# A change to a kernel

A Trainium2 kernel in raw Bass. Each change is traced through the code before it is run; then its result is given, and at the end why.

## The inputs

The reference program's inputs, by name, type and shape:

~~~text
L0_attn_hidden_states: float32 [2, 1024, 512]
L0_attn_W_in: float32 [512, 4640]
L0_attn_b_in: float32 [4640]
L0_attn_conv_w: float32 [2560, 4]
L0_attn_conv_b: float32 [2560]
L0_attn_A_log: float32 [32]
L0_attn_D_param: float32 [32]
L0_attn_dt_bias: float32 [32]
L0_attn_norm_w: float32 [2048]
L0_attn_W_out: float32 [2048, 512]
L0_attn_b_out: float32 [512]
L0_attn_mup_vector: float32 [4640]
L0_ffn_gate_w: float32 [8, 512]
L0_ffn_expert_w: float32 [8, 512, 512]
L0_ffn_expert_b: float32 [8, 512]
~~~

## The kernel

This version passes the check below. Parts that the changes do not touch are left out, as marked.

~~~python
from contextlib import ExitStack
import concourse.bass as bass
from concourse import mybir
# ... lines 4 to 9 stand in the diff
ACT = mybir.ActivationFunctionType
AX_X = mybir.AxisListType.X
ds = bass.ds
D = 512
KD = D // P
TOKENS = 2 * 1024
NT = TOKENS // P
QT = 4
NQ = NT // QT
BLK = QT * P
NE = 8
MAX_SLOT_TILES = 2 * NT + NE - 1
U = 3
SLOT_LOOPS = MAX_SLOT_TILES // U
assert SLOT_LOOPS * U == MAX_SLOT_TILES
NH, HD, NG, NS = 32, 64, 8, 32
GH = NH // NG
D_SSM = NH * HD
GC = D_SSM // NG
CT = GC // P
# ... lines 30 to 35 left out
EPS = 1e-5
IN_TILES = 5
BC, XA, XB, ZA, ZB = range(IN_TILES)
# ... lines 39 to 48 left out
class Steps:
    def __init__(self, engine, sem):
        self.engine, self.sem, self.n, self.turn = engine, sem, 0, None
    def did(self, ins):
        ins.then_inc(self.sem, 1)
        self.n += 1
        return self.value()
    def value(self):
        return self.n if self.turn is None else self.turn + self.n
    def wait(self, value=None):
        self.engine.wait_ge(self.sem, self.value() if value is None else value)
    def then(self, ins):
        self.did(ins)
        self.wait()
    def enter(self, i, first, per):
        self.turn, self.start, self.per = (i - first) * per, self.n, per
    def leave(self, turns):
        assert self.n - self.start == self.per, (self.n - self.start, self.per)
        self.n, self.turn = self.start + turns * self.per, None
def build(nc, hidden, w_in, b_in, conv_w, conv_b, a_log, d_param, dt_bias, norm_w, w_out, b_out,
          mup, gate_w, expert_w, expert_b, out):
    ctx = ExitStack()
    with ctx:
        def sb(name, shape, dt=F32):
            return ctx.enter_context(nc.sbuf_tensor(name, shape, dt))
        def sem(name):
# ... lines 75 to 81 stand in the diff
        banks = [ctx.enter_context(nc.psum_tensor(f"bank{i}", [P, 512], F32)) for i in range(8)]
        xres = sb("xres", [P, NT, D])
        ident = sb("ident", [P, P])
        ones = sb("ones", [P, P])
# ... lines 86 to 108 stand in the diff
            def __init__(self, n):
# ... lines 110 to 119 stand in the diff
                self.logits_done = sem(f"{n}_logits_done")
                self.best_ready = sem(f"{n}_best_ready")
# ... lines 122 to 130 stand in the diff
                self.y_ready = sem(f"{n}_y_ready")
                self.picked = sem(f"{n}_picked")
                self.stored = sem(f"{n}_stored")
                self.xg_in = [sem(f"{n}_xg_in{u}") for u in range(U)]
                self.y_out = [sem(f"{n}_y_out{u}") for u in range(U)]
                self.y_in = [sem(f"{n}_y_in{i}") for i in range(QT)]
# ... lines 137 to 151 stand in the diff
                self.best_at = sb("best_at", [P, NT, 8], U32)
                self.pick = sb("pick", [P, 2, NT])
                self.one_hot = sb("one_hot", [P, 2, NT, NE])
                self.sent = sb("sent", [P, NT, NE])
                self.rank = sb("rank", [P, NT, NE])
                self.counts = sb("counts", [P, NE, NT])
                self.offsets = sb("offsets", [P, NE, NT])
                self.total = sb("total", [P, 4, NE])
                self.total_i = sb("total_i", [P, 2, NE], I32)
                self.bounds = sb("bounds", [P, 1 + NE])
                self.slot_f = sb("slot_f", [P, 2, NT])
                self.slot_i = sb("slot_i", [P, 2, NT], U32)
# ... lines 164 to 167 left out
        mixes = [Mix("mix1"), Mix("mix2")]
        mid = Norm("mid")
# ... lines 170 to 175 left out
        w_dt_hi, w_dt_split, b_out_added = sem("w_dt_hi"), sem("w_dt_split"), sem("b_out_added")
# ... lines 177 to 184 left out
        decay_ready, tok_ready = sem("decay_ready"), sem("tok_ready")
        weights_ready = sem("weights_ready")
        chunk_done, state_ready = sem("chunk_done"), sem("state_ready")
# ... lines 188 to 242 stand in the diff
                    sp.dma_start(out_rows[:, q * QT:(q + 1) * QT, :], xres[:, q * QT:(q + 1) * QT, :]).then_inc(m.stored, 16)
# ... lines 244 to 272 stand in the diff
                pe.wait_ge(m.xg_ready, i * U + u + 1)
                for k in range(KD):
                    last = nc.tensor.transpose(turn_bank[u][:, k * P:(k + 1) * P], m.xg[:, u, k * P:(k + 1) * P], ident[:])
                last.then_inc(m.turned, 1)
            def expert(i, u):
                pe.wait_ge(m.xg_ready, U + i * U + u + 1)
                pe.wait_ge(m.y_ready, i * U + u + 1)
                e = pe.value_load(m.emap_i[0:1, ds(i * U + u, 1)], min_val=0, max_val=(NE - 1) * D)
                for k in range(KD):
# ... lines 282 to 284 left out
            pe.sem_inc(m.turned, U)
            pe.sem_inc(m.product_done, U)
            turn_slots(0, 0)
            pe.wait_ge(m.map_ready, 1)
            if m is mixes[0]:
                pe.wait_ge(experts_in, 16 * NE)
            else:
                pe.wait_ge(experts_again, 16 * NE)
            with pe.Fori(0, SLOT_LOOPS - 1) as i:
                for u in range(U):
                    turn_slots(i + (u + 1) // U, (u + 1) % U)
                    expert(i, u)
            n = SLOT_LOOPS - 1
            for u in range(U):
                if u < U - 1:
                    turn_slots(n, u + 1)
# ... lines 301 to 310 stand in the diff
            with act.Fori(0, SLOT_LOOPS) as i:
                for u in range(U):
                    act.wait_ge(m.turned, U + i * U + u + 1)
# ... lines 314 to 349 stand in the diff
            for t in range(NT):
                st.did(nc.vector.max_index(m.best_at[:, t, :], m.best[:, t, :], m.logits[:, t, :]))
            nc.vector.tensor_tensor(m.gate_e[:, 0, :], m.best[:, :, 1], m.best[:, :, 0], ALU.subtract).then_inc(m.best_ready, 1)
            st.wait()
            st.then(nc.vector.tensor_copy(m.pick[:, :, :].rearrange("p j t -> p t j"), m.best_at[:, :, 0:2]))
            for j in range(2):
                st.did(nc.vector.tensor_tensor(m.one_hot[:, j, :, :], iota_e[:, None, :].to_broadcast([P, NT, NE]),
                                               m.pick[:, j, :, None].to_broadcast([P, NT, NE]), ALU.is_equal))
            st.wait()
            nc.vector.tensor_tensor(m.sent[:], m.one_hot[:, 0, :, :], m.one_hot[:, 1, :, :], ALU.add).then_inc(m.sent_ready, 1)
# ... lines 360 to 374 left out
            for e in range(NE):
                st.did(nc.vector.tensor_tensor_scan(m.offsets[:, e, :], m.counts[:, e, :], m.zeros[:, 0:NT], m.bounds[:, e:e + 1],
                                                    ALU.add, ALU.add))
            st.wait()
            st.then(nc.vector.tensor_tensor(m.offsets[:], m.offsets[:], m.counts[:], ALU.subtract))
            st.then(nc.vector.tensor_tensor(m.rank[:], m.rank[:], m.offsets[:, :, :].rearrange("p e t -> p t e"), ALU.add))
            for j in range(2):
                st.did(nc.vector.tensor_tensor(m.one_hot[:, j, :, :], m.one_hot[:, j, :, :], m.rank[:], ALU.mult))
            st.wait()
# ... lines 384 to 394 stand in the diff
            dve.wait_ge(m.map_ready, 1)
            dve.wait_ge(bias_in, 16 if m is mixes[0] else 32)
            with dve.Fori(0, SLOT_LOOPS) as i:
                for u in range(U):
                    dve.wait_ge(m.product_done, U + i * U + u + 1)
                    dve.wait_ge(m.y_out[u], i * 16 + 16)
                    e = dve.value_load(m.emap_i[0:1, ds(i * U + u, 1)], min_val=0, max_val=(NE - 1) * D)
                    nc.vector.tensor_tensor(m.y_sb[:, u, :], [banks[4], banks[5], banks[6]][u][:], m.eb[:, ds(e, D)], ALU.add
                                            ).then_inc(m.y_ready, 1)
        def pick_pool(pool, m, t):
            i, q = t % QT, t // QT
            if t == 0:
                for u in range(U):
                    pool.wait_ge(m.y_out[u], 16 * SLOT_LOOPS + 16)
            if q:
                pool.wait_ge(m.picked, t - QT + 1)
            for j in range(2):
                nc.gpsimd.indirect_dma_start(m.y_pick[:, i, j, :], None, slots_out[:, :],
                                             bass.IndirectOffsetOnAxis(m.slot_i[:, j, t:t + 1], 0)).then_inc(m.y_in[i], 16)
        def pick_vector(dve, st, m, q, i):
            row = xres[:, ds(q * QT + i, 1), :].rearrange("p a d -> p (a d)")
            dve.wait_ge(m.y_in[i], q * 32 + 32)
            st.then(nc.vector.scalar_tensor_tensor(row, m.y_pick[:, i, 0, :], m.gates[:, 0, ds(q * QT + i, 1)], row, ALU.mult, ALU.add))
            nc.vector.scalar_tensor_tensor(row, m.y_pick[:, i, 1, :], m.gates[:, 1, ds(q * QT + i, 1)], row, ALU.mult, ALU.add
                                           ).then_inc(m.picked, 1)
# ... lines 420 to 430 left out
        @block1.sync
        def _(sp):
            for q in range(NQ):
# ... lines 434 to 443 stand in the diff
            mix_sync(sp, mixes[0], False)
        @block1.scalar
        def _(act):
            def rows(dst, src):
                act.dma_start(dst, src).then_inc(rows_in, 16)
            r = NG * CT
# ... lines 450 to 462 left out
            act.dma_start(m.eb[:], expert_b.rearrange("e d -> (e d)").partition_broadcast(P)).then_inc(bias_in, 16)
            mix_scalar(act, mixes[0])
        @block1.gpsimd
        def _(pool):
            nc.gpsimd.memset(ones[:], 1.0).then_inc(s_pool, 1)
            nc.gpsimd.memset(le_half[:], 0.5).then_inc(s_pool, 1)
            pool.wait_ge(s_pool, 2)
            def mask(dst, src, op, row, col):
                nc.gpsimd.affine_select(out=dst[:], in_=src[:], pattern=[[col, P]], compare_op=op, fill=0.0, base=0,
                                        channel_multiplier=row).then_inc(s_pool, 1)
            mask(ident, ones, ALU.is_equal, 1, -1)
            mask(le, ones, ALU.is_ge, -1, 1)
            mask(le_half, le_half, ALU.is_ge, -1, 1)
            nc.gpsimd.iota(iota_e[:], pattern=[[1, NE]], base=0, channel_multiplier=0, allow_small_or_imprecise_dtypes=True
                           ).then_inc(s_pool, 1)
# ... lines 478 to 492 stand in the diff
                st.did(nc.vector.memset(heads_own[h * NS:(h + 1) * NS, h:h + 1], 1.0))
            dve.wait_ge(rows_in, 16 * 20)
            nc.vector.tensor_copy(rows_a[96:96 + NG * CT, :].rearrange("r (h c) -> r h c", h=2),
                                  d_rows[96:96 + NG * CT, :, None].to_broadcast([NG * CT, 2, HD])).then_inc(d_wide, 1)
            dve.wait_ge(gate_T, 1)
            nc.vector.tensor_copy(gw_T[:], banks[0][:, 0:KD * NE].rearrange("p (k e) -> p k e", k=KD)).then_inc(gate_ready, 1)
            dve.wait_ge(params_T, 1)
            r = NG * CT
# ... lines 501 to 512 left out
            st.wait()
            st.did(nc.vector.tensor_tensor(par[:, P_BX, :], col(0), par[:, P_MX, :], ALU.mult))
            st.did(nc.vector.tensor_tensor(par[:, P_BZ, :], col(1), par[:, P_MZ, :], ALU.mult))
            st.did(nc.vector.tensor_tensor(parb[:, Q_B, :], parb[:, Q_B, :], parb[:, Q_M, :], ALU.mult))
            last = TAPS - 1
            st.did(nc.vector.tensor_tensor(par[:, P_LM, :], par[:, P_TAP + last, :], par[:, P_MX, :], ALU.mult))
            st.did(nc.vector.tensor_tensor(parb[:, Q_LM, :], parb[:, Q_TAP + last, :], parb[:, Q_M, :], ALU.mult))
            st.wait()
            st.did(nc.vector.tensor_tensor(par[:, P_LB, :], par[:, P_TAP + last, :], par[:, P_BX, :], ALU.mult))
            st.then(nc.vector.tensor_tensor(parb[:, Q_LB, :], parb[:, Q_TAP + last, :], parb[:, Q_B, :], ALU.mult))
            st.did(nc.vector.tensor_tensor(par[:, P_LB, :], par[:, P_LB, :], par[:, P_CB, :], ALU.add))
# ... lines 524 to 536 stand in the diff
            pe.wait_ge(masks_made, 1)
            pe.wait_ge(gate_in, 16)
            for k in range(KD):
                last = nc.tensor.transpose(banks[0][:, k * NE:(k + 1) * NE], rows_gate[0:NE, k * P:(k + 1) * P], ident[0:NE, 0:NE])
            last.then_inc(gate_T, 1)
            pe.wait_ge(d_wide, 1)
            r = NG * CT
            nc.tensor.transpose(banks[1][:, 0:7 * r], rows_a[0:7 * r, :], ident[0:7 * r, 0:7 * r])
# ... lines 545 to 560 left out
        def sb(name, shape, dt=F32):
            return phase.enter_context(nc.sbuf_tensor(name, shape, dt))
        HI, LO = range(2)
        xn = [sb(f"xn_{p}", [P, KD, TOKENS], F32R) for p in ("hi", "lo")]
# ... lines 565 to 578 left out
        x_c = sb("x_c", [P, 2, CT, BLK])
# ... lines 580 to 582 left out
        z_c = sb("z_c", [P, 2, CT, BLK])
# ... lines 584 to 592 left out
        state = sb("state", [P, GC])
        state_in = sb("state_in", [P, GC])
        dt_blk = sb("dt_blk", [P, 2, QT * GH])
# ... lines 596 to 602 stand in the diff
        sp_a, sp_d = z_c[:, 0, 0, :], z_c[:, 0, 1, :]
        sp_b, sp_c = th_z[:, 0, :], th_z[:, 1, :]
        class At:
# ... lines 606 to 640 left out
        def chunk_start(pe, b, c):
# ... lines 642 to 660 left out
            nc.tensor.transpose(banks[3][:, P + GC:P + GC + NS], bc_c[0:NS, b.par, t], ident[0:NS, 0:NS]).then_inc(turn_done, 1)
# ... lines 662 to 728 left out
        def take_in(act, b, i):
            act.wait_ge(in_done, b.count(IN_TILES, i + 1))
            src = banks[(b.k * IN_TILES + i) % 2]
            if i in (ZA, ZB):
# ... lines 733 to 737 left out
                act.sem_inc(waited, 1)
# ... lines 739 to 755 left out
            act.sem_inc(waited, 1)
            nc.scalar.copy(raw[:, 0:PAD], raw[:, BLK:BLK + PAD] if b.half else no_steps[:]).then_inc(last_kept, 1)
            nc.scalar.activation(conv, src[:], ACT.Identity, bias=ol, scale=sl)
            act.wait_ge(last_kept, b.count(3, i + 1))
            act.sem_inc(waited, 1)
# ... lines 761 to 772 left out
        def repeat_da(act, b, c):
            if not (b.first and c < 2):
                act.wait_ge(turn_done, b.count(QT, c - 1))
            act.sem_inc(waited, 1)
            where = ds(b.grp * (NT * GH) + (b.tb * QT + c) * GH, GH)
# ... lines 778 to 792 left out
        def take_y(act, b):
# ... lines 794 to 796 left out
            nc.scalar.copy(y_part[HI][:], x_c[:, b.par, :, :]).then_inc(y_hi_made, 1)
            nc.scalar.activation(z_c[:, b.par, :, :], x_c[:, b.par, :, :], ACT.Square).then_inc(sq_ready, 1)
        def split_wo_hi(act, b):
# ... lines 800 to 802 left out
            act.sem_inc(waited, 1)
# ... lines 804 to 835 left out
        def split_wo_lo(dve, b):
            dve.wait_ge(wo_hi_made, b.in_group(1, 1))
            dve.sem_inc(waited, 1)
# ... lines 839 to 842 left out
        def split_y_lo(dve, b):
            dve.wait_ge(y_hi_made, b.count(1, 1))
            nc.vector.tensor_tensor(y_part[LO][:], x_c[:, b.par, :, :], y_part[HI][:].bitcast(F32), ALU.subtract).then_inc(y_split, 1)
        def convolve(dve, st, b, i):
# ... lines 847 to 854 left out
            for k in range(PAD):
                ins = nc.vector.scalar_tensor_tensor(dst, src[:, k:k + BLK], w[k], dst, ALU.mult, ALU.add)
# ... lines 857 to 859 left out
        def silu(dve, b, i):
            dve.wait_ge(tanh_done, b.count(3, i + 1))
            v = bc_c[:, b.par, :] if i == BC else x_c[:, b.par, i - XA, :]
            nc.vector.scalar_tensor_tensor(v, th_x[:], 1.0, v, ALU.add, ALU.mult).then_inc(silu_done, 1)
        def gate_z(dve, b):
            dve.wait_ge(in_taken, b.count(IN_TILES, IN_TILES))
            nc.vector.scalar_tensor_tensor(z_c[:, b.par, :, :], th_z[:], 1.0, z_c[:, b.par, :, :], ALU.add, ALU.mult).then_inc(z_done, 1)
# ... lines 867 to 876 left out
        def mean_square(dve):
            nc.vector.tensor_scalar(v_grp[:], banks[4][:, P + GC:P + GC + QT], 0.25 / GC, EPS, ALU.mult, ALU.add).then_inc(v_ready, 1)
        def chunk_state(dve, st, b, c):
# ... lines 880 to 883 left out
            if fresh:
                ins = nc.vector.tensor_tensor(state[:, :].rearrange("p (h c) -> p h c", h=GH), banks[4][:, P:P + GC].rearrange("p (h c) -> p h c", h=GH),
                     heads_own[:, :, None].to_broadcast([P, GH, HD]), ALU.mult)
            else:
                st.then(nc.vector.tensor_tensor(state_in[:, :].rearrange("p (h c) -> p h c", h=GH), banks[4][:, P:P + GC].rearrange("p (h c) -> p h c", h=GH),
                     heads_own[:, :, None].to_broadcast([P, GH, HD]), ALU.mult))
                ins = nc.vector.scalar_tensor_tensor(state[:], state[:], e_cum[:, c % 2, P - 1:P], state_in[:], ALU.mult, ALU.add)
            ins.then_inc(state_ready, 1)
        def add_out(dve, b, i):
            dve.wait_ge(out_done, b.count(QT, i + 1))
            if i == 0:
                dve.wait_ge(rs_ready, b.count(1, 1))
            row = xres[:, b.tb * QT + i, :]
            nc.vector.scalar_tensor_tensor(row, banks[7][:], rs_grp[:, i:i + 1], row, ALU.mult, ALU.add).then_inc(out_added, 1)
        def finish_y(dve, st, b):
# ... lines 899 to 901 left out
            st.wait()
            dve.wait_ge(z_done, b.count(1, 1))
            nc.vector.tensor_tensor(x_c[:, b.par, :, :], x_c[:, b.par, :, :], z_c[:, b.par, :, :], ALU.mult).then_inc(y_ready, 1)
# ... lines 905 to 924 left out
        def pool_dt(pool, b):
            if not b.before(2):
                pool.wait_ge(weights_ready, b.plus(-1).count(QT))
            pool.sem_inc(waited, 1)
            nc.gpsimd.tensor_copy(dt_blk[:, b.par, :], dt_all[:, ds(b.grp * (NT * GH) + b.tb * QT * GH, QT * GH)]
                                  ).then_inc(dt_blk_made, 1)
        def pool_segments(pool, b, c):
            if not (b.first and c < 2):
                pool.wait_ge(seg_done, b.count(QT, c - 1))
            pool.sem_inc(waited, 1)
            where = ds(b.grp * (NT * GH) + (b.tb * QT + c) * GH, GH)
            nc.gpsimd.tensor_tensor(r_seg[:, c % 2, :, :, :], da[:, :, where].bitcast(F32)[:, :, :, None].to_broadcast([P, 2, GH, P]),
                                    le[:, None, None, :].to_broadcast([P, 2, GH, P]), ALU.mult).then_inc(r_made, 1)
        def pool_decays(pool, st, b, c):
# ... lines 939 to 946 left out
            st.wait()
            last = nc.gpsimd.tensor_tensor(b_dec[:], x_tok[:, None, GC:GC + NS].to_broadcast([P, GH, NS]),
                                           w_dec[:, :, None].to_broadcast([P, GH, NS]), ALU.mult)
# ... lines 950 to 952 left out
        def pool_block(pool, st, b):
            for c in range(QT):
                pool_decays(pool, st, b, c)
                nx = b.plus((c + 2) // QT)
                if not (b.last and c >= 2):
# ... lines 958 to 964 stand in the diff
            for i in range(IN_TILES):
                if i >= 2:
                    sp.wait_ge(w_split, g * IN_TILES + (i - 1))
                elif not isinstance(g, int):
                    sp.wait_ge(wo_split, g)
                if not isinstance(g, int):
                    sp.sem_inc(waited, 1)
                if i == BC:
                    sp.dma_start(w_raw[:, 0, :, 0:NS], w_in_rows[:, :, ds(g * NS + B0, NS)]).then_inc(w_loaded[i], 16)
                    sp.dma_start(w_raw[:, 0, :, NS:2 * NS], w_in_rows[:, :, ds(g * NS + C0, NS)]).then_inc(w_loaded[i], 16)
                else:
                    base = X0 + (i - XA) * P if i in (XA, XB) else (i - ZA) * P
                    sp.dma_start(w_raw[:, i % 2, :, :], w_in_rows[:, :, ds(g * GC + base, P)]).then_inc(w_loaded[i], 16)
            sp.wait_ge(w_split, g * IN_TILES + IN_TILES)
            if not isinstance(g, int):
                sp.sem_inc(waited, 1)
            sp.dma_start(wo_raw, w_out_rows[ds(g, 1), :, :, :].rearrange("a p c n -> p (a c) n")).then_inc(wo_loaded, 16)
# ... lines 982 to 984 left out
        def _(sp):
            sp.dma_start(w_dt_raw, w_in_rows[:, :, DT0:DT0 + NH]).then_inc(dtw_in, 16)
            sp.dma_start(b_out_all[:], b_out.partition_broadcast(P)).then_inc(dtw_in, 16)
            for n, v in enumerate((b_in[DT0:DT0 + NH], mup[DT0:DT0 + NH], dt_bias, a_log)):
                sp.dma_start(dt_vec[:, n, :], v.partition_broadcast(P)).then_inc(dtw_in, 16)
            load_group(sp, 0)
            with sp.Fori(1, NG) as g:
                load_group(sp, g)
        @block2.scalar
# ... lines 994 to 1005 stand in the diff
            act.wait_ge(soft_in, 1)
            nc.scalar.activation(dt_vec[:, 0, :], dt_vec[:, 3, :], ACT.Exp).then_inc(a_exp, 1)
            nc.scalar.activation(sp_c, sp_b, ACT.Exp, scale=-1.0).then_inc(soft_exp, 1)
            act.wait_ge(soft_exp, 1)
            nc.scalar.activation(sp_b, sp_c, ACT.Ln, bias=1.0).then_inc(soft_ln, 1)
# ... lines 1011 to 1017 stand in the diff
            take_in(act, b, XB)
            repeat_c(act, b)
# ... lines 1020 to 1034 left out
        def _(dve):
            st = Steps(dve, s_mix)
            st.did(nc.vector.memset(no_steps[:], 0.0))
            st.did(nc.vector.tensor_scalar(gt_r[:], le[:], -1.0, 1.0, ALU.mult, ALU.add))
# ... lines 1039 to 1055 stand in the diff
            def by_head(v):
                return v.rearrange("p (g h) -> p g h", g=NG)[:, :, None, :].to_broadcast([P, NG, NT, GH])
            def wide(v):
# ... lines 1059 to 1061 left out
            st.then(nc.vector.tensor_tensor(wide(sp_a), banks[4][:].rearrange("p (t g h) -> p g t h", t=NT, g=NG),
                                            by_head(dt_vec[:, 0, :]), ALU.add))
            st.then(nc.vector.tensor_tensor(wide(sp_a), wide(sp_a), by_head(dt_vec[:, 1, :]), ALU.mult))
# ... lines 1065 to 1080 left out
            nc.vector.tensor_tensor(da[:, LO, :], sp_b, da[:, HI, :].bitcast(F32), ALU.subtract).then_inc(dt_ready, 1)
# ... lines 1082 to 1087 left out
            with dve.Fori(0, NG - 1) as g:
# ... lines 1089 to 1091 left out
                st.leave(NG - 1)
# ... lines 1093 to 1097 left out
            mean_square(dve)
            for i in range(QT):
                add_out(dve, b, i)
# ... lines 1101 to 1112 stand in the diff
            pool_dt(pool, b)
            pool_segments(pool, b, 0)
            pool_segments(pool, b, 1)
            pool_block(pool, st, b)
            with pool.Fori(0, NG - 1) as g:
                st.enter(g, 0, POOL_STEPS_PER_GROUP)
                for k in range(1, NQ + 1):
                    pool_block(pool, st, At(g, k))
                st.leave(NG - 1)
# ... lines 1122 to 1135 stand in the diff
                                                    w_dt[pw][:, k, :], start=(k == 0 and n == 0), stop=(k == KD - 1 and n == 2))
# ... lines 1137 to 1148 stand in the diff
            b = At(0, 0)
            for i in range(IN_TILES):
                in_tile(pe, b, i)
            tensor_block(pe, b)
            with pe.Fori(0, NG - 1) as g:
# ... lines 1154 to 1169 left out
        def _(sp):
            for e in range(NE):
                sp.dma_start(mixes[1].ew[:, e * KD * D:(e + 1) * KD * D].rearrange("p (k o) -> p k o", k=KD),
                             expert_w[e].rearrange("(k p) o -> p k o", p=P)).then_inc(experts_again, 16)
            sp.dma_start(mixes[1].eb[:], expert_b.rearrange("e d -> (e d)").partition_broadcast(P)).then_inc(bias_in, 16)
            mix_sync(sp, mixes[1], True)
        @block3.scalar
        def _(act):
# ... lines 1178 to 1191 stand in the diff
                    pick_vector(dve, st, mixes[1], q, i)
                st.leave(NQ)
        @block3.tensor
        def _(pe):
            mix_tensor(pe, mixes[1])
# ... lines 1197 to 1216 left out
~~~

## The check

Each version is built for the chip and then run in the instruction-level simulator with its race detector on. The run must end, and the outputs must be finite and agree with the reference within bounds. A version can fail by a data race, a semaphore race, a deadlock, NaN or inf, wrong values, a read of memory that it has not written, or a refusal by the build. The simulator fills memory that was never written with NaN and refuses most reads of bytes that still belong to an earlier tile.

## Change 1, to the kernel above

~~~diff
--- before.py
+++ after.py
@@ -4,6 +4,7 @@
 P = 128
 F32 = mybir.dt.float32
 F32R = mybir.dt.float32r
+F16 = mybir.dt.float16
 I32 = mybir.dt.int32
 U32 = mybir.dt.uint32
 ALU = mybir.AluOpType
@@ -75,7 +76,7 @@
             return ctx.enter_context(nc.semaphore(name))
         x_rows = hidden.rearrange("b l d -> (b l) d").rearrange("(t p) d -> p t d", p=P)
         out_rows = out.rearrange("b l d -> (b l) d").rearrange("(t p) d -> p t d", p=P)
-        slots_in = nc.dram_tensor("slots_in", [MAX_SLOT_TILES * P, D], F32)
+        xn_rows = nc.dram_tensor("xn_rows", [TOKENS, D], F32)
         slots_out = nc.dram_tensor("slots_out", [MAX_SLOT_TILES * P, D], F32)
         w_in_rows = w_in.rearrange("(k p) n -> p k n", p=P)
         w_out_rows = w_out.rearrange("(g c p) n -> g p c n", c=CT, p=P)
@@ -86,23 +87,26 @@
         le = sb("le", [P, P])
         le_half = sb("le_half", [P, P])
         heads_own = sb("heads_own", [P, GH])
-        minus_half = sb("minus_half", [P, QT])
+        minus_half = sb("minus_half", [P, NT])
         gw_T = sb("gw_T", [P, KD, NE])
         iota_e = sb("iota_e", [P, NE])
         tile_start = sb("tile_start", [P, MAX_SLOT_TILES])
         par = sb("par", [P, NPAR, NG * CT])
         parb = sb("parb", [P, NPARB, NG])
+        iota_p = sb("iota_p", [P, P])
+        token_id = sb("token_id", [P, NT])
         stats = sb("stats", [P, QT, 6])
         mean_var = sb("mean_var", [P, QT, 2])
-        var_eps = sb("var_eps", [P, QT])
-        rstd = sb("rstd", [P, QT])
+        mean = sb("mean", [P, NT])
+        var_eps = sb("var_eps", [P, NT])
+        rstd = sb("rstd", [P, NT])
         s_dve, s_pool, a_exp = sem("dve_step"), sem("pool_step"), sem("a_exp")
         waited = sem("waited")
         s_mix, s_last = sem("dve_mixer_step"), sem("dve_last_step")
         x_in = [sem(f"x_in{q}") for q in range(NQ)]
-        gate_in, experts_in, bias_in, zeros_out = sem("gate_in"), sem("experts_in"), sem("bias_in"), sem("zeros_out")
+        gate_in, experts_in, bias_in = sem("gate_in"), sem("experts_in"), sem("bias_in")
         rows_in, dtw_in = sem("rows_in"), sem("dtw_in")
-        masks_made, zeros_made = sem("masks_made"), sem("zeros_made")
+        masks_made = sem("masks_made")
         d_wide, params_T, params_made, gate_T, gate_ready = (
             sem("d_wide"), sem("params_T"), sem("params_made"), sem("gate_T"), sem("gate_ready"))
         class Norm:
@@ -110,10 +114,10 @@
                 self.var_ready = sem(f"{n}_var_ready")
                 self.rstd_ready = sem(f"{n}_rstd_ready")
                 self.xn_ready = sem(f"{n}_xn_ready")
-                self.kept = sem(f"{n}_xn_kept")
                 self.turned = sem(f"{n}_xn_turned")
                 self.xt_ready = sem(f"{n}_xt_ready")
                 self.xt_used = sem(f"{n}_xt_used")
+                self.stored = [sem(f"{n}_xn_stored{h}") for h in range(2)]
         class Mix:
             def __init__(self, n):
                 self.name, self.norm = n, Norm(n)
@@ -122,9 +126,10 @@
                 self.gate_exp = sem(f"{n}_gate_exp")
                 self.sent_ready = sem(f"{n}_sent_ready")
                 self.ranks_done = sem(f"{n}_ranks_done")
-                self.slots_ready = sem(f"{n}_slots_ready")
                 self.map_ready = sem(f"{n}_map_ready")
-                self.scattered = sem(f"{n}_scattered")
+                self.hot_ready = sem(f"{n}_hot_ready")
+                self.table_done = sem(f"{n}_table_done")
+                self.table_ready = sem(f"{n}_table_ready")
                 self.turned = sem(f"{n}_turned")
                 self.xg_ready = sem(f"{n}_xg_ready")
                 self.product_done = sem(f"{n}_product_done")
@@ -137,15 +142,21 @@
             def allocate(self, stack):
                 def sb(name, shape, dt=F32):
                     return stack.enter_context(nc.sbuf_tensor(f"{self.name}_{name}", shape, dt))
-                self.xn_tok = sb("xn_tok", [P, NT, D])
                 self.ew = sb("ew", [P, NE * KD * D])
                 self.eb = sb("eb", [P, NE * D])
-                self.xg = self.norm.xn_now = sb("xn_now", [P, QT, D])
-                self.xt = self.norm.xt = sb("xt", [P, 2, KD, P])
+                self.xn = sb("xn", [P, 2, QT, D])
+                self.norm.slots = [self.xn[:, n // QT, n % QT, :] for n in range(2 * QT)]
+                self.xt = sb("xt", [P, QT, KD, P])
+                self.xg = sb("xg", [P, U, D])
+                self.hot_low = sb("hot_low", [P, 2 * NT, P], F16)
+                self.hot_high = sb("hot_high", [P, 2 * NT, MAX_SLOT_TILES], F16)
+                self.slot_part_i = sb("slot_part_i", [P, 2, 2, NT], U32)
+                self.slot_part = sb("slot_part", [P, 2, 2, NT])
+                self.table = sb("table", [P, MAX_SLOT_TILES], U32)
                 self.xg_T = sb("xg_T", [P, U, KD, P])
                 self.y_sb = sb("y_sb", [P, U, D])
                 self.y_pick = sb("y_pick", [P, QT, 2, D])
-                self.zeros = sb("zeros", [P, D])
+                self.zeros = sb("zeros", [P, NT])
                 self.lt = sb("lt", [P, P])
                 self.logits = sb("logits", [P, NT, NE])
                 self.best = sb("best", [P, NT, 8])
@@ -188,55 +199,55 @@
         z_done, y_ready, sq_ready = sem("z_done"), sem("y_ready"), sem("sq_ready")
         v_ready, rs_ready = sem("v_ready"), sem("rs_ready")
         out_done, out_added = sem("out_done"), sem("out_added")
-        def norm_vector(dve, st, nm, q, tile_ready):
+        def norm_stats(dve, st, nm, q):
             for i in range(QT):
-                tile_ready(i)
-                dve.sem_inc(waited, 1)
                 st.did(nc.vector.bn_stats(stats[:, i, :], xres[:, ds(q * QT + i, 1), :].rearrange("p a d -> p (a d)")))
             st.wait()
             dve.sem_inc(waited, 1)
             for i in range(QT):
                 st.did(nc.vector.bn_aggr(mean_var[:, i, :], stats[:, i, :]))
             st.wait()
-            nc.vector.tensor_scalar(var_eps[:], mean_var[:, :, 1], EPS, None, ALU.add).then_inc(nm.var_ready, 1)
+            dve.sem_inc(waited, 1)
+            st.then(nc.vector.tensor_copy(mean[:, ds(q * QT, QT)], mean_var[:, :, 0]))
+            dve.sem_inc(waited, 1)
+            nc.vector.tensor_scalar(var_eps[:, ds(q * QT, QT)], mean_var[:, :, 1], EPS, None, ALU.add
+                                    ).then_inc(nm.var_ready, 1)
+        def norm_apply(dve, nm, q):
             dve.wait_ge(nm.rstd_ready, q + 1)
             for i in range(QT):
-                dve.wait_ge(nm.turned, q * QT + i + 1)
-                dve.wait_ge(nm.kept, q * QT + i + 1)
-                nc.vector.tensor_scalar(nm.xn_now[:, i, :], xres[:, ds(q * QT + i, 1), :].rearrange("p a d -> p (a d)"),
-                                        mean_var[:, i, 0:1], rstd[:, i:i + 1], ALU.subtract, ALU.mult
-                                        ).then_inc(nm.xn_ready, 1)
-        def norm_pool_rstd(pool, nm, q):
+                t = q * QT + i
+                if t >= 2 * QT:
+                    dve.wait_ge(nm.turned, t - 2 * QT + 1)
+                    if nm is not mid:
+                        dve.wait_ge(nm.stored[q % 2], 16)
+                nc.vector.tensor_scalar(nm.slots[t % (2 * QT)], xres[:, t, :], mean[:, t:t + 1], rstd[:, t:t + 1],
+                                        ALU.subtract, ALU.mult).then_inc(nm.xn_ready, 1)
+        def norm_rstd(pool, nm, q):
             pool.wait_ge(nm.var_ready, q + 1)
-            nc.gpsimd.tensor_tensor(rstd[:], var_eps[:], minus_half[:], ALU.pow).then_inc(nm.rstd_ready, 1)
-        def norm_turn(pe, nm, q, i):
-            pe.wait_ge(nm.xn_ready, q * QT + i + 1)
-            pe.wait_ge(nm.xt_ready, q * QT + i + 1)
+            nc.gpsimd.tensor_tensor(rstd[:, q * QT:(q + 1) * QT], var_eps[:, q * QT:(q + 1) * QT], minus_half[:, 0:QT], ALU.pow
+                                    ).then_inc(nm.rstd_ready, 1)
+        def norm_turn(pe, nm, t):
+            pe.wait_ge(nm.xn_ready, t + 1)
+            if t >= QT:
+                if nm is mid:
+                    pe.wait_ge(nm.xt_used, t - QT + 1)
+                else:
+                    pe.wait_ge(nm.xt_ready, t - QT + 1)
             for k in range(KD):
-                last = nc.tensor.transpose(banks[i % 2][:, k * P:(k + 1) * P], nm.xn_now[:, i, k * P:(k + 1) * P], ident[:])
+                last = nc.tensor.transpose(banks[t % QT][:, k * P:(k + 1) * P], nm.slots[t % (2 * QT)][:, k * P:(k + 1) * P], ident[:])
             last.then_inc(nm.turned, 1)
-        def norm_copy(act, nm, q, i):
-            act.wait_ge(nm.turned, QT + q * QT + i + 1)
-            act.wait_ge(nm.xt_used, q * QT + i + 1)
-            return nc.scalar.copy(nm.xt[:, i % 2, :, :].rearrange("p k t -> p (k t)"), banks[i % 2][:])
         def mix_sync(sp, m, last):
-            def load(i, u):
-                sp.wait_ge(m.turned, i * U + u + 1)
-                sp.dma_start(m.xg[:, u, :], slots_in[ds((i * U + u) * P, P), :]).then_inc(m.xg_in[u], 16)
+            nm = m.norm
+            for q in range(NQ):
+                sp.wait_ge(nm.xn_ready, (q + 1) * QT)
+                sp.dma_start(xn_rows[q * BLK:(q + 1) * BLK, :].rearrange("(t p) d -> p t d", p=P), m.xn[:, q % 2, :, :]
+                             ).then_inc(nm.stored[q % 2], 16)
             def store(i, u):
                 sp.wait_ge(m.y_ready, U + i * U + u + 1)
                 sp.dma_start(slots_out[ds((i * U + u) * P, P), :], m.y_sb[:, u, :]).then_inc(m.y_out[u], 16)
-            sp.wait_ge(m.scattered, 2 * NT * 16)
-            load(0, 0)
-            load(0, 1)
-            with sp.Fori(0, SLOT_LOOPS - 1) as i:
+            with sp.Fori(0, SLOT_LOOPS) as i:
                 for u in range(U):
-                    load(i + (u + 2) // U, (u + 2) % U)
                     store(i, u)
-            n = SLOT_LOOPS - 1
-            load(n, 2)
-            for u in range(U):
-                store(n, u)
             if last:
                 for q in range(NQ):
                     sp.wait_ge(m.picked, QT * (q + 1))
@@ -244,29 +255,28 @@
                 sp.wait_ge(m.stored, 16 * NQ)
         def mix_tensor(pe, m):
             nm = m.norm
-            def turn(q, i):
-                norm_turn(pe, nm, q, i)
-            def gate(q, i):
-                pe.wait_ge(nm.xt_ready, 2 + q * QT + i + 1)
+            def gate(t):
+                pe.wait_ge(nm.xt_ready, t + 1)
                 for k in range(KD):
-                    last = nc.tensor.matmul(banks[2][:, i * NE:(i + 1) * NE], m.xt[:, i % 2, k, :], gw_T[:, k, :],
+                    last = nc.tensor.matmul(banks[4][:, t * NE:(t + 1) * NE], m.xt[:, t % QT, k, :], gw_T[:, k, :],
                                             start=(k == 0), stop=(k == KD - 1))
                 last.then_inc(nm.xt_used, 1)
-            pe.sem_inc(nm.turned, QT)
-            pe.sem_inc(nm.xt_used, 2)
             pe.wait_ge(masks_made, 1)
             pe.wait_ge(gate_ready, 1)
-            with pe.Fori(0, NQ) as q:
-                pe.wait_ge(m.logits_done, q + 1)
-                turn(q, 0)
-                for i in range(1, QT):
-                    turn(q, i)
-                    gate(q, i - 1)
-                gate(q, QT - 1)
+            for t in range(NT):
+                norm_turn(pe, nm, t)
+                if t:
+                    gate(t - 1)
+            gate(NT - 1)
             pe.wait_ge(m.sent_ready, 1)
             flat = m.sent[:, :, :].rearrange("p t e -> p (t e)")
             nc.tensor.matmul(banks[3][:, 0:P], m.lt[:], flat, start=True, stop=True)
             nc.tensor.matmul(banks[3][:, P:2 * P], ones[:], flat, start=True, stop=True).then_inc(m.ranks_done, 1)
+            for n in range(2 * NT):
+                pe.wait_ge(m.hot_ready, n + 1)
+                last = nc.tensor.matmul(banks[2][:, 0:MAX_SLOT_TILES], m.hot_low[:, n, :], m.hot_high[:, n, :],
+                                        start=(n == 0), stop=(n == 2 * NT - 1))
+            last.then_inc(m.table_done, 1)
             turn_bank, out_bank = [banks[0], banks[1], banks[7]], [banks[4], banks[5], banks[6]]
             def turn_slots(i, u):
                 pe.wait_ge(m.xg_in[u], i * 16 + 16)
@@ -301,10 +311,11 @@
                 expert(n, u)
         def mix_scalar(act, m):
             nm = m.norm
-            act.sem_inc(nm.xt_ready, 2)
-            with act.Fori(0, NQ) as q:
-                for i in range(QT):
-                    norm_copy(act, nm, q, i).then_inc(nm.xt_ready, 1)
+            for t in range(NT):
+                act.wait_ge(nm.turned, t + 1)
+                if t >= QT:
+                    act.wait_ge(nm.xt_used, t - QT + 1)
+                nc.scalar.copy(m.xt[:, t % QT, :, :].rearrange("p k t -> p (k t)"), banks[t % QT][:]).then_inc(nm.xt_ready, 1)
             act.wait_ge(m.best_ready, 1)
             nc.scalar.activation(m.gate_e[:, 1, :], m.gate_e[:, 0, :], ACT.Exp).then_inc(m.gate_exp, 1)
             act.sem_inc(m.xg_ready, U)
@@ -314,36 +325,30 @@
                     act.wait_ge(m.product_done, i * U + u + 1)
                     nc.scalar.copy(m.xg_T[:, u, :, :].rearrange("p k t -> p (k t)"), [banks[0], banks[1], banks[7]][u][:]
                                    ).then_inc(m.xg_ready, 1)
-        def mix_pool(pool, m, first):
+        def mix_pool(pool, m):
+            for q in range(NQ):
+                norm_rstd(pool, m.norm, q)
+            for h in range(2):
+                pool.wait_ge(m.norm.stored[h], 16 * NQ // 2)
+            pool.wait_ge(m.table_ready, 1)
+            for n in range(MAX_SLOT_TILES):
+                pool.wait_ge(m.turned, n + 1)
+                nc.gpsimd.indirect_dma_start(m.xg[:, n % U, :], None, xn_rows[:, :],
+                                             bass.IndirectOffsetOnAxis(m.table[:, n:n + 1], 0)).then_inc(m.xg_in[n % U], 16)
+        def mix_vector(dve, st, m, block_ready):
             nm = m.norm
-            pool.sem_inc(nm.kept, QT)
-            with pool.Fori(0, NQ) as q:
-                norm_pool_rstd(pool, nm, q)
-                for i in range(QT):
-                    pool.wait_ge(nm.xn_ready, q * QT + i + 1)
-                    nc.gpsimd.tensor_copy(m.xn_tok[:, ds(q * QT + i, 1), :].rearrange("p a d -> p (a d)"), nm.xn_now[:, i, :]
-                                          ).then_inc(nm.kept, 1)
-            pool.wait_ge(nm.kept, QT + NT)
-            pool.wait_ge(m.slots_ready, 1)
-            if first:
-                pool.wait_ge(zeros_out, 16 * SLOT_LOOPS)
-            for t in range(NT):
-                for j in range(2):
-                    nc.gpsimd.indirect_dma_start(slots_in[:, :], bass.IndirectOffsetOnAxis(m.slot_i[:, j, t:t + 1], 0),
-                                                 m.xn_tok[:, t, :], None).then_inc(m.scattered, 16)
-        def mix_vector(dve, st, m, tile_ready):
-            nm = m.norm
-            dve.sem_inc(m.logits_done, 1)
             dve.wait_ge(masks_made, 1)
             st.did(nc.vector.tensor_tensor(m.lt[:], le[:], ident[:], ALU.subtract))
-            with dve.Fori(0, NQ) as q:
-                st.enter(q, 0, 2 * QT)
-                norm_vector(dve, st, nm, q, lambda i: tile_ready(q, i))
-                st.leave(NQ)
-                dve.wait_ge(nm.xt_used, 2 + q * QT + QT)
-                nc.vector.tensor_copy(m.logits[:, ds(q * QT, QT), :].rearrange("p t e -> p (t e)"), banks[2][:, 0:QT * NE]
-                                      ).then_inc(m.logits_done, 1)
-            dve.wait_ge(m.logits_done, 1 + NQ)
+            st.did(nc.vector.memset(m.zeros[:], 0.0))
+            block_ready(0)
+            norm_stats(dve, st, nm, 0)
+            for q in range(NQ):
+                if q < NQ - 1:
+                    block_ready(q + 1)
+                    norm_stats(dve, st, nm, q + 1)
+                norm_apply(dve, nm, q)
+            dve.wait_ge(nm.xt_used, NT)
+            st.then(nc.vector.tensor_copy(m.logits[:, :, :].rearrange("p t e -> p (t e)"), banks[4][:, 0:NT * NE]))
             for t in range(NT):
                 st.did(nc.vector.max(m.best[:, t, :], m.logits[:, t, :]))
             st.wait()
@@ -384,11 +389,22 @@
             for j in range(2):
                 st.did(nc.vector.tensor_reduce(m.slot_f[:, j, :], m.one_hot[:, j, :, :], AX_X, ALU.add))
             st.wait()
-            nc.vector.tensor_copy(m.slot_i[:], m.slot_f[:]).then_inc(m.slots_ready, 1)
+            st.then(nc.vector.tensor_copy(m.slot_i[:], m.slot_f[:]))
+            st.did(nc.vector.tensor_scalar(m.slot_part_i[:, 0, :, :], m.slot_i[:], P - 1, None, ALU.bitwise_and))
+            st.did(nc.vector.tensor_scalar(m.slot_part_i[:, 1, :, :], m.slot_i[:], 7, None, ALU.logical_shift_right))
+            st.wait()
+            st.then(nc.vector.tensor_copy(m.slot_part[:], m.slot_part_i[:]))
+            for n in range(2 * NT):
+                j, t = n // NT, n % NT
+                nc.vector.tensor_scalar(m.hot_low[:, n, :], iota_p[:], m.slot_part[:, 0, j, t:t + 1], None, ALU.is_equal)
+                nc.vector.tensor_scalar(m.hot_high[:, n, :], iota_p[:, 0:MAX_SLOT_TILES], m.slot_part[:, 1, j, t:t + 1],
+                                        token_id[:, t:t + 1], ALU.is_equal, ALU.mult).then_inc(m.hot_ready, 1)
             st.then(nc.vector.tensor_scalar(m.emap[:], tile_start[:], m.bounds[:, 1:2], None, ALU.is_ge))
             for e in range(1, NE):
                 st.then(nc.vector.scalar_tensor_tensor(m.emap[:], tile_start[:], m.bounds[:, 1 + e:2 + e], m.emap[:], ALU.is_ge, ALU.add))
             nc.vector.tensor_scalar(m.emap_i[:], m.emap[:], float(NE - 1), float(D), ALU.min, ALU.mult).then_inc(m.map_ready, 1)
+            dve.wait_ge(m.table_done, 1)
+            nc.vector.tensor_copy(m.table[:], banks[2][:, 0:MAX_SLOT_TILES]).then_inc(m.table_ready, 1)
             dve.sem_inc(m.y_ready, U)
             for u in range(U):
                 dve.sem_inc(m.y_out[u], 16)
@@ -434,10 +450,6 @@
                 sp.dma_start(xres[:, q * QT:(q + 1) * QT, :], x_rows[:, q * QT:(q + 1) * QT, :]).then_inc(x_in[q], 16)
                 if q == 0:
                     sp.dma_start(rows_gate[0:NE, :], gate_w).then_inc(gate_in, 16)
-            sp.wait_ge(zeros_made, 1)
-            for n in range(SLOT_LOOPS):
-                sp.dma_start(slots_in[n * U * P:(n + 1) * U * P, :].rearrange("(u p) d -> p u d", p=P),
-                             m.zeros[:, None, :].to_broadcast([P, U, D])).then_inc(zeros_out, 16)
             for e in range(NE):
                 sp.dma_start(m.ew[:, e * KD * D:(e + 1) * KD * D].rearrange("p (k o) -> p k o", k=KD),
                              expert_w[e].rearrange("(k p) o -> p k o", p=P)).then_inc(experts_in, 16)
@@ -478,15 +490,20 @@
             nc.gpsimd.iota(tile_start[:], pattern=[[P, MAX_SLOT_TILES]], base=0, channel_multiplier=0,
                            allow_small_or_imprecise_dtypes=True).then_inc(s_pool, 1)
             nc.gpsimd.memset(minus_half[:], -0.5).then_inc(s_pool, 1)
-            pool.wait_ge(s_pool, 8)
+            nc.gpsimd.iota(iota_p[:], pattern=[[1, P]], base=0, channel_multiplier=0, allow_small_or_imprecise_dtypes=True
+                           ).then_inc(s_pool, 1)
+            nc.gpsimd.iota(token_id[:], pattern=[[P, NT]], base=0, channel_multiplier=1, allow_small_or_imprecise_dtypes=True
+                           ).then_inc(s_pool, 1)
+            pool.wait_ge(s_pool, 10)
             pool.sem_inc(masks_made, 1)
-            mix_pool(pool, mixes[0], True)
+            mix_pool(pool, mixes[0])
             for t in range(NT):
                 pick_pool(pool, mixes[0], t)
+            for q in range(NQ):
+                norm_rstd(pool, mid, q)
         @block1.vector
         def _(dve):
             st = Steps(dve, s_dve)
-            nc.vector.memset(m.zeros[:], 0.0).then_inc(zeros_made, 1)
             st.did(nc.vector.memset(heads_own[:], 0.0))
             st.wait()
             for h in range(GH):
@@ -524,13 +541,14 @@
             st.did(nc.vector.tensor_tensor(parb[:, Q_LB, :], parb[:, Q_LB, :], parb[:, Q_CB, :], ALU.add))
             st.wait()
             nc.vector.tensor_scalar(par[:, P_HBZ, :], par[:, P_BZ, :], 0.5, None, ALU.mult).then_inc(params_made, 1)
-            for q in range(NQ):
-                dve.wait_ge(x_in[q], 16)
-            mix_vector(dve, st, mixes[0], lambda q, i: None)
+            mix_vector(dve, st, mixes[0], lambda q: dve.wait_ge(x_in[q], 16))
             with dve.Fori(0, NQ) as q:
-                st.enter(q, 0, QT)
+                st.enter(q, 0, 3 * QT + 1)
                 for i in range(QT):
                     pick_vector(dve, st, mixes[0], q, i)
+                dve.wait_ge(mixes[0].picked, q * QT + QT)
+                dve.sem_inc(waited, 1)
+                norm_stats(dve, st, mid, q)
                 st.leave(NQ)
         @block1.tensor
         def _(pe):
@@ -596,7 +614,7 @@
         v_grp = sb("v_grp", [P, QT])
         rs_grp = sb("rs_grp", [P, QT])
         w_dt = [sb(f"w_dt_{p}", [P, KD, NH], F32R) for p in ("hi", "lo")]
-        mid.xn_now = z_c[:, :, :, :].rearrange("p a j t -> p (a j) t")
+        mid.slots = [buf[:, n // CT, n % CT, :] for buf in (z_c, x_c) for n in range(2 * CT)]
         b_out_all = th_x
         w_dt_raw = wts[:, :, 0:NH]
         dt_vec = decay[:, :, 0:NH]
@@ -958,7 +976,7 @@
                     pool_segments(pool, nx, (c + 2) % QT)
                 if c == 0 and not b.first:
                     pool.wait_ge(v_ready, b.count(1))
-                    nc.gpsimd.tensor_tensor(rs_grp[:], v_grp[:], minus_half[:], ALU.pow).then_inc(rs_ready, 1)
+                    nc.gpsimd.tensor_tensor(rs_grp[:], v_grp[:], minus_half[:, 0:QT], ALU.pow).then_inc(rs_ready, 1)
                 if c == 2 and not b.last:
                     pool_dt(pool, nx)
         def load_group(sp, g):
@@ -994,12 +1012,10 @@
         def _(act):
             act.wait_ge(dtw_in, 16 * 6)
             nc.scalar.copy(w_dt[HI][:], w_dt_raw).then_inc(w_dt_hi, 1)
-            with act.Fori(0, NQ) as q:
-                for i in range(QT):
-                    act.wait_ge(mid.turned, QT + q * QT + i + 1)
-                    act.sem_inc(waited, 1)
-                    nc.scalar.copy(xn[HI][:, :, ds((q * QT + i) * P, P)], banks[i][:].rearrange("p (k t) -> p k t", k=KD)
-                                   ).then_inc(mid.xt_ready, 1)
+            for t in range(NT):
+                act.wait_ge(mid.turned, t + 1)
+                nc.scalar.copy(xn[HI][:, :, t * P:(t + 1) * P], banks[t % QT][:].rearrange("p (k t) -> p k t", k=KD)
+                               ).then_inc(mid.xt_ready, 1)
             b = At(0, 0)
             for i in (BC, XA):
                 split_w_hi(act, b, i)
@@ -1011,7 +1027,6 @@
             for i in (XB, ZA, ZB):
                 split_w_hi(act, b, i)
             act.wait_ge(b_out_added, NT)
-            act.wait_ge(mid.turned, QT + NT)
             take_in(act, b, BC)
             take_in(act, b, XA)
             tanh_conv(act, b, BC)
@@ -1039,17 +1054,17 @@
             st.did(nc.vector.tensor_copy(le_r[:], le[:]))
             dve.wait_ge(w_dt_hi, 1)
             nc.vector.tensor_tensor(w_dt[LO][:], w_dt_raw, w_dt[HI][:].bitcast(F32), ALU.subtract).then_inc(w_dt_split, 1)
-            dve.sem_inc(mid.kept, QT)
-            with dve.Fori(0, NQ) as q:
-                st.enter(q, 0, 2 * QT)
-                norm_vector(dve, st, mid, q, lambda i: None)
-                for i in range(QT):
-                    dve.wait_ge(mid.xt_ready, q * QT + i + 1)
-                    dve.sem_inc(waited, 1)
-                    where = ds((q * QT + i) * P, P)
-                    nc.vector.tensor_tensor(xn[LO][:, :, where], banks[i][:].rearrange("p (k t) -> p k t", k=KD),
-                                            xn[HI][:, :, where].bitcast(F32), ALU.subtract).then_inc(mid.kept, 1)
-                st.leave(NQ)
+            def norm_lo(q):
+                for t in range(q * QT, (q + 1) * QT):
+                    dve.wait_ge(mid.xt_ready, t + 1)
+                    where = slice(t * P, (t + 1) * P)
+                    nc.vector.tensor_tensor(xn[LO][:, :, where], banks[t % QT][:].rearrange("p (k t) -> p k t", k=KD),
+                                            xn[HI][:, :, where].bitcast(F32), ALU.subtract).then_inc(mid.xt_used, 1)
+            for q in range(NQ):
+                norm_apply(dve, mid, q)
+                if q:
+                    norm_lo(q - 1)
+            norm_lo(NQ - 1)
             b = At(0, 0)
             for i in (BC, XA):
                 split_w_lo(dve, b, i)
@@ -1101,12 +1116,9 @@
         @block2.gpsimd
         def _(pool):
             pool.wait_ge(dtw_in, 16 * 6)
-            for q in range(NQ):
-                norm_pool_rstd(pool, mid, q)
-                for i in range(QT):
-                    pool.wait_ge(mid.xn_ready, q * QT + i + 1)
-                    row = xres[:, q * QT + i, :]
-                    nc.gpsimd.tensor_tensor(row, row, b_out_all[:], ALU.add).then_inc(b_out_added, 1)
+            for t in range(NT):
+                pool.wait_ge(mid.xn_ready, t + 1)
+                nc.gpsimd.tensor_tensor(xres[:, t, :], xres[:, t, :], b_out_all[:], ALU.add).then_inc(b_out_added, 1)
             st = Steps(pool, pool_step)
             pool.wait_ge(dt_ready, 1)
             b = At(0, 0)
@@ -1122,14 +1134,12 @@
             for k in range(1, NQ):
                 pool_block(pool, st, At(NG - 1, k))
             pool.wait_ge(v_ready, BLOCKS)
-            nc.gpsimd.tensor_tensor(rs_grp[:], v_grp[:], minus_half[:], ALU.pow).then_inc(rs_ready, 1)
+            nc.gpsimd.tensor_tensor(rs_grp[:], v_grp[:], minus_half[:, 0:QT], ALU.pow).then_inc(rs_ready, 1)
         @block2.tensor
         def _(pe):
-            pe.sem_inc(mid.turned, QT)
             def dt_products(q):
-                for i in range(QT):
-                    t = q * QT + i
-                    pe.wait_ge(mid.kept, QT + t + 1)
+                for t in range(q * QT, (q + 1) * QT):
+                    pe.wait_ge(mid.xt_used, t + 1)
                     for k in range(KD):
                         for n, (px, pw) in enumerate(((HI, HI), (HI, LO), (LO, HI))):
                             last = nc.tensor.matmul(banks[4][:, t * NH:(t + 1) * NH], xn[px][:, k, t * P:(t + 1) * P],
@@ -1137,12 +1147,8 @@
                 return last
             pe.wait_ge(w_dt_split, 1)
             for q in range(NQ):
-                for i in range(QT):
-                    pe.wait_ge(mid.xn_ready, q * QT + i + 1)
-                    pe.wait_ge(mid.kept, q * QT + i + 1)
-                    for k in range(KD):
-                        last = nc.tensor.transpose(banks[i][:, k * P:(k + 1) * P], mid.xn_now[:, i, k * P:(k + 1) * P], ident[:])
-                    last.then_inc(mid.turned, 1)
+                for t in range(q * QT, (q + 1) * QT):
+                    norm_turn(pe, mid, t)
                 if q:
                     dt_products(q - 1)
             dt_products(NQ - 1).then_inc(dt_done, 1)
@@ -1178,14 +1184,13 @@
             mix_scalar(act, mixes[1])
         @block3.gpsimd
         def _(pool):
-            mix_pool(pool, mixes[1], False)
+            mix_pool(pool, mixes[1])
             for t in range(NT):
                 pick_pool(pool, mixes[1], t)
         @block3.vector
         def _(dve):
             st = Steps(dve, s_last)
-            st.did(nc.vector.memset(mixes[1].zeros[:, 0:NT], 0.0))
-            mix_vector(dve, st, mixes[1], lambda q, i: None)
+            mix_vector(dve, st, mixes[1], lambda q: None)
             with dve.Fori(0, NQ) as q:
                 st.enter(q, 0, QT)
                 for i in range(QT):
~~~

### Trace

1. Hunks in order.
- Header: `F16`. DRAM `slots_in` becomes `xn_rows` [2048, 512].
- Globals: `minus_half`, `var_eps`, `rstd` widen to NT=16; `mean`, `iota_p`, `token_id` are new. `zeros_out`, `zeros_made` go.
- Norm: `kept` out, `stored[2]` in. Mix: `slots_ready`, `scattered` out; `hot_ready`, `table_done`, `table_ready` in.
- allocate: `xn_tok` and the shared `xg`/`xn_now` out; `xn`, 4-deep `xt`, own `xg`, `hot_*`, `slot_part*`, `table` in.
- norm helpers: stats, apply, rstd and turn split; banks 0-3.
- mix_sync, mix_tensor, mix_scalar, mix_pool, mix_vector: normalised rows are stored; an inverse table is made in bank 2; rows are gathered. Logits move to bank 4.
- Block 1: zero stores out, two iotas in, mid statistics moved here. Block 2: `mid.slots` in `z_c` and `x_c`, new mid pipeline. Block 3: call signatures.

2. Space. Removed per Mix: 32 KiB + 8 + 4 + 2 = 46 KiB per partition. Added: `xn` 16384, `xt` 8192, `xg` 6144, `hot_low` 32·128·2 = 8192, `hot_high` 32·39·2 = 2496, the rest 256+256+156+64. That is about 41 KiB, so the Mix phases shrink. Globals grow by under 1 KiB. The phase-2 total cannot be formed from printed lines. Per Norm and Mix the semaphores change by -2-3-4+6+6 = +3; the total is not printed either.

3. Statistics. `norm_stats` issues 4 `bn_stats`, waits, 4 `bn_aggr`, waits, copies `mean` and waits, then `var_eps`. Can `bn_aggr` of q+1 overwrite `mean_var` while `var_eps` of q still reads it? Four later `bn_stats` and `st.wait()` on the same engine lie between; the Trainium skill's PSUM page calls the VectorE queue strict FIFO. An ordered pipeline with a wait on a later instruction closes it. In block 1's loop the count per turn is 4 from `st.then` in `pick_vector`, plus 4+4+1: 13 = `3 * QT + 1`, so `leave` holds. The rows just picked are read after `dve.wait_ge(mixes[0].picked, q * QT + QT)`; `picked` rises once per row, so 4, 8, 12, 16 are exact.

4. rstd. Pool waits `var_ready` q+1 and writes columns 4q..4q+3; `norm_apply` waits `rstd_ready` q+1. For mid, Pool runs `norm_rstd` after all picks are issued, and DVE's pick loop waits for nothing from it beyond the picks. No cycle. The mid overwrite of `rstd` follows `mid.var_ready`, issued by DVE long after its mix1 reads.

5. Mix norm pipeline by hand. t=0: DVE writes slot 0; PE turns into bank 0; ACT waits `turned` 1, copies to xt 0. t=4: PE waits `xt_ready` 1 before bank 0 again; ACT waits `xt_used` 1 before xt 0 again. gate(0) comes after turn 1, so turn 4 and copy 4 both have their suppliers behind them. t=8: DVE waits `turned` 1 and `stored[0]` 16. t=15: `turned` 8, `stored[1]` 16. SP stores q=0 after `xn_ready` 4 without needing t=8. No deadlock.

6. Can `stored[0] >= 16` be met by increments of two DMAs in flight? The second DMA on it (q=2) waits `xn_ready` 12, which follows every DVE wait at q=2. Pool then waits 16·4//2 = 32 on each, the full count of two. The semaphore-mixing hazard of the DMA page is absent.

7. Banks. gate writes `banks[4][:, t*8:t*8+8]`, each group finished before the next start. A start clears bits, not data, over the bank, by the skill's PSUM page, so earlier logits stay. DVE reads after `xt_used` 16. Banks 0 and 1 were used for the parameter transposes: PE waits `gate_ready`, and turn(1) waits `xn_ready` 2, which DVE issues after its printed parameter work. Bank 3 for ranks follows `sent_ready`, after all copies; bank 2 likewise. Lines 545 to 560 are left out.

8. Table. `slot_i` up to 39·128-1 = 4991: low part `& 127`, high part `>> 7` up to 38, both U32 in and out, then copied to F32 with a wait. `hot_low[token, low]`, `hot_high[token, high] * token_id`; the product over 128 tokens gives [128, 39], summed over 32 matmuls, n==0 starting. `token_id` = 128t+p, at most 2047, exact in fp16 (11 significant bits); each slot has at most one token, so the fp32 sum is exact. Empty slots read token 0, a valid row. `xn_rows` order `(t p)` agrees with that id.

9. Who writes the operands? `iota_p` and `token_id` come from Pool iotas; `s_pool` counts 2+3+1+1+1+1+1 = 10, as waited, then `masks_made`. DVE waits it. `zeros[:, 0:NT]` is now written for both mixes with `st.did` and later waited.

10. Only `hot_high` carries `hot_ready`. Can PE see an unfinished `hot_low[n]`? It is the immediately preceding instruction of the same strict FIFO engine, and the increment fires at completion of the later one. In hardware terms that orders it; the skill does not say how a race detector treats it, so some doubt remains. A read-after-write on the same engine does not occur here.

11. Gather. `pool.wait_ge(m.table_ready, 1)`; n=0..2 pass once PE's `sem_inc(m.turned, U)` has run; n=3 needs turned 4, that is slot 0 transposed; n=38 needs 39, that is tile 35, same slot 38%3 = 2. PE waits `xg_in[u]` i·16+16 before each read, so one DMA per semaphore is in flight. PE reaches the `sem_inc` after the table matmuls, whose inputs DVE emits before waiting `table_done`. No cycle. `slot_i` in `pick_pool` lost `slots_ready`, but `table_ready` comes after DVE waited on that copy.

12. SP store loop over 13 trips: `y_ready` U+3i+u+1, per-slot `y_out` as before. Its removed loads were the only ones needing `scattered`, also gone.

13. Block 2. CT = 2, so `slots` has 4 from `z_c` and 4 from `x_c`, each [128, 512]. DVE: apply 0, apply 1, lo 0, apply 2, lo 1, apply 3, lo 2, lo 3. PE turn 4 needs `xt_used` 1 from lo 0, whose `xt_ready` 1..4 come from turns 0..3. apply 2 needs turned 1..4; apply 3 needs 5..8, available after lo 0. dt(0) needs `xt_used` 4. All progress. Bank reuse at t waits for DVE's second read, itself after ACT's copy.

14. Was the removed `act.wait_ge(mid.turned, QT + NT)` needed for `x_c`? ACT's own loop waits `mid.turned` up to 16 before any `take_in`, so conv writes follow every transpose. `sp_a` in `z_c` is written after the dt products, queued behind all turns. Pool adds bias to `xres[:, t, :]` after `xn_ready` t+1, and the statistics were already taken in block 1.

15. Weighing: no fault was found. The riskiest new access is PE's read of `hot_low`, closed by FIFO order ahead of the `hot_ready` increment; next is the reuse of `xn` under the store, closed by `dve.wait_ge(nm.stored[q % 2], 16)`. Unprinted parameter lines and the phase-2 space are the remaining doubt. The forecast is a pass.

Verdict before the run: it passes the check (chance of passing: 82 in 100).

### Result

The version passed the check.

## Why change 1 passed

A near version failed with a semaphore race:

~~~text
SemaphoreRace: DVE (I-626) waits for semaphore $127 mix1_xn_stored >= 16, which can be met by SP (I-66) (incremented it to 16) and also by SP (I-68) (incremented it to 32): on hardware the wait may pass after either.
~~~

From that version to this one (the hunks that bear on the fault; 3 others are left out):

~~~diff
--- before.py
+++ after.py
@@ -117,5 +118,5 @@
                 self.xt_ready = sem(f"{n}_xt_ready")
                 self.xt_used = sem(f"{n}_xt_used")
-                self.stored = sem(f"{n}_xn_stored")
+                self.stored = [sem(f"{n}_xn_stored{h}") for h in range(2)]
         class Mix:
             def __init__(self, n):
@@ -217,6 +220,6 @@
                     dve.wait_ge(nm.turned, t - 2 * QT + 1)
                     if nm is not mid:
-                        dve.wait_ge(nm.stored, 16 * (q - 1))
-                nc.vector.tensor_scalar(nm.slots[t % (2 * QT)], xres[:, t, :], mean_var[:, t, 0:1], rstd[:, t:t + 1],
+                        dve.wait_ge(nm.stored[q % 2], 16)
+                nc.vector.tensor_scalar(nm.slots[t % (2 * QT)], xres[:, t, :], mean[:, t:t + 1], rstd[:, t:t + 1],
                                         ALU.subtract, ALU.mult).then_inc(nm.xn_ready, 1)
         def norm_rstd(pool, nm, q):
@@ -239,5 +242,5 @@
                 sp.wait_ge(nm.xn_ready, (q + 1) * QT)
                 sp.dma_start(xn_rows[q * BLK:(q + 1) * BLK, :].rearrange("(t p) d -> p t d", p=P), m.xn[:, q % 2, :, :]
-                             ).then_inc(nm.stored, 16)
+                             ).then_inc(nm.stored[q % 2], 16)
             def store(i, u):
                 sp.wait_ge(m.y_ready, U + i * U + u + 1)
@@ -326,5 +329,6 @@
             for q in range(NQ):
                 norm_rstd(pool, m.norm, q)
-            pool.wait_ge(m.norm.stored, 16 * NQ)
+            for h in range(2):
+                pool.wait_ge(m.norm.stored[h], 16 * NQ // 2)
             pool.wait_ge(m.table_ready, 1)
             for n in range(MAX_SLOT_TILES):
~~~

The change could most easily have broken where `norm_apply` overwrites `xn` halves that a DMA is still storing. For q=2 and q=3 the wait is `dve.wait_ge(nm.stored[q % 2], 16)`. SP stores q=0 and q=2 on `stored[0]`, q=1 and q=3 on `stored[1]`. The q=2 store is held by `sp.wait_ge(nm.xn_ready, (q + 1) * QT)`, that is 12, and DVE reaches 12 only after its own wait at q=2 has passed. So only the first store can bring `stored[0]` to 16; the same holds for `stored[1]` and 16 at q=3.

The near version had one semaphore, `nm.stored`, and waited for `16 * (q - 1)`. The q=1 store needs only `xn_ready` 8, which the DVE wait at q=2 does not hold back, so the stores of q=0 and q=1 can be in flight together. Their increments mix, and 16 need not mean that the first store is done. The message names this: the wait for 16 can be met by I-66 and also by I-68, which raised it to 32; these are likely the stores of q=0 and q=1. The message states the hazard; the rule is on the Trainium skill's DMA page: one semaphore per in-flight slot.

The trace in hindsight. The forecast was right. Step 6 decided it, with step 5 supplying the waits.
Step 2's space count is right: "Removed per Mix: 32 KiB + 8 + 4 + 2 = 46 KiB". `xn_tok` is 32 KiB, `xn_now` 8, old `xt` 4, and `zeros` shrinks from 2048 to 64 bytes; step 2's added list already counts the 64, and the net is a shrink of about 5 KiB.
Its semaphore count, "-2-3-4+6+6 = +3", is right as a total over the kernel, though it is worded "Per Norm and Mix". Per Mix, `kept`, `slots_ready` and `scattered` go and two `stored` plus three others come: +2, twice; Norm `mid` gains 1; two globals go: 4 + 1 - 2 = +3 in all, the same sum.
Step 10's doubt on `hot_low` is settled for the checker; the chip was not run.
Step 7 partly rested on left-out lines.

To carry over. When a change stores a double buffer by DMA and reuses its halves, check whether a second store can be issued before the wait on the first is met and without waiting for the first store's completion itself; if so, a wait for the first store alone needs a semaphore of its own for each half.
